# A change to a kernel

A Trainium2 kernel in raw Bass. Each change is traced through the code before it is run; then its result is given, and at the end why.

## The inputs

The reference program's inputs, by name, type and shape:

~~~text
L0_attn_x: float32 [1, 1024, 256]
L0_attn_Wq: float32 [16, 256, 16]
L0_attn_bq: float32 [16, 16]
L0_attn_Wk: float32 [16, 256, 16]
L0_attn_bk: float32 [16, 16]
L0_attn_Wv: float32 [16, 256, 16]
L0_attn_bv: float32 [16, 16]
L0_attn_Wo: float32 [256, 256]
L0_attn_bo: float32 [256]
L0_ffn_router_w: float32 [32, 256]
L0_ffn_router_b: float32 [32]
L0_ffn_gate_w: float32 [32, 192, 256]
L0_ffn_up_w: float32 [32, 192, 256]
L0_ffn_down_w: float32 [32, 256, 192]
L0_ffn_shared_gate_w: float32 [192, 256]
L0_ffn_shared_up_w: float32 [192, 256]
L0_ffn_shared_down_w: float32 [256, 192]
L1_attn_wq: float32 [256, 256]
L1_attn_wk: float32 [256, 256]
L1_attn_wv: float32 [256, 256]
L1_attn_wo: float32 [256, 256]
L1_ffn_w_norm: float32 [256]
L1_ffn_w_router: float32 [256, 32]
L1_ffn_w_gate: float32 [32, 256, 176]
L1_ffn_w_up: float32 [32, 256, 176]
L1_ffn_w_down: float32 [32, 176, 256]
L1_ffn_sw_gate: float32 [256, 704]
L1_ffn_sw_up: float32 [256, 704]
L1_ffn_sw_down: float32 [704, 256]
L1_ffn_w_shared_gate: float32 [256, 1]
~~~

## The kernel

This version passes the check below. Parts that the changes do not touch are left out, as marked.

~~~python
import numpy as np
import concourse.bass as bass
from concourse import mybir
from contextlib import ExitStack
F32 = mybir.dt.float32
BF16 = mybir.dt.bfloat16
I32 = mybir.dt.int32
U32 = mybir.dt.uint32
ALU = mybir.AluOpType
ACT = mybir.ActivationFunctionType
AX = mybir.AxisListType
P = 128
T = 1024
NT = T // P
D = 256
KD = D // P
H = 16
DH = D // H
HG = 4
NG = H // HG
CH = 512
NC = T // CH
TPC = CH // P
E = 32
K = 4
# ... lines 26 to 32 left out
Q_PARTS = (0, 0, 0, 1, 1, 1, 2)
K_PARTS = (0, 1, 2, 0, 1, 2, 0)
# ... lines 35 to 38 left out
KQ = NPROD * DH
NSH = 2
KX = KQ + NSH
GP = HG * DH
INTER = (192, 176)
SHARED = (192, 704)
HALF = P // 2
FULL = 1
SFULL = tuple(w // P for w in SHARED)
# ... lines 48 to 50 left out
TILES = (64, 32)
NROWT = K * T // P
NTILE = (NROWT + E - 1, E)
E0 = (0, NTILE[0])
NR = (E, E + 1)
RING = 4
ROW_RING = 8
OUT_RING = 4
LAG = RING - 1
# ... lines 60 to 63 left out
QT = NT // QUARTERS
ON_PE = ((2, 3, 6, 7), (6, 7))
def uses(g, ring):
    return g // ring + 1
# ... lines 68 to 75 left out
RANKS, LISTS = 0, 1
# ... lines 77 to 99 left out
RB = 3
# ... lines 101 to 157 left out
DVE_PARTS = ((0, 0), (0, 1))
POOL_PARTS = ((1, 0), (1, 1))
# ... lines 160 to 174 left out
    def step(self, ins):
        self.n += 1
        ins.then_inc(self.sem, 1)
    def wait(self, back=0):
        self.eng.wait_ge(self.sem, self.n - back)
    def until(self, n):
        self.eng.wait_ge(self.sem, n)
    def link(self, ins):
        self.step(ins)
        self.wait()
def build(nc, a, out):
    ctx = ExitStack()
    with ctx:
        sems = {}
        def S(name):
            if name not in sems:
                sems[name] = ctx.enter_context(nc.semaphore(name))
            return sems[name]
# ... lines 193 to 205 left out
        def sb(name, shape, dt=F32):
            return ctx.enter_context(nc.sbuf_tensor(name, shape, dt))
# ... lines 208 to 212 left out
        hb = sb("hb", [P, NT, D])
# ... lines 214 to 216 left out
        before = sb("before", [P, P], BF16)
        ones = sb("ones", [P, P], BF16)
# ... lines 219 to 233 left out
        V = sb("V", [P, NT, H, 32])
        w_sgu = sb("w_sgu", [P, KD, 2 * SHARED[1]])
# ... lines 236 to 239 left out
        QA = sb("QA", [P, H, T], BF16)
        KA = sb("KA", [P, H, T], BF16)
        X = sb("X", [P, 10240])
# ... lines 243 to 275 left out
        def gate_diag(x, k):
            n = (K * x + k) * P
            return diags[0][:, n:n + P] if x < PARTS else diags[1][:, k * P:(k + 1) * P]
        eact = X[:, 2048:3072].rearrange("p (r n) -> p r n", r=RING)
        esilu = X[:, 3072:4096].rearrange("p (r n) -> p r n", r=RING)
# ... lines 281 to 288 stand in the diff
        w_ex = KAf[:, 0:ROW_RING * EW].rearrange("p (r n) -> p r n", r=ROW_RING)
        w_rest = X[:, 6144:6144 + ROW_RING // 2 * D].rearrange("p (r n) -> p r n", r=ROW_RING // 2)
# ... lines 291 to 295 left out
        lane = sb("lane", [P, 1])
        token = [sb(f"token{L}", [P, TILES[L]], I32) for L in range(2)]
        row_of_slot = [sb(f"row_of_slot{L}", [P, NROWT], I32) for L in range(2)]
        row_limit = sb("row_limit", [P, 1])
        spare_row = sb("spare_row", [P, TILES[0]])
        token_less = X[:, 7168:7168 + TILES[0]]
        filler = X[:, 7232:7232 + TILES[0]]
        token_rows_i = X[:, 7424:7424 + TILES[0]].bitcast(I32)
# ... lines 304 to 332 stand in the diff
        tix = sb("tix", [P, NT, 8], U32)
        picked = sb("picked", [P, NT, E], BF16)
        gate = sb("gate", [P, NT, K])
        gall = sb("gall", [P, NT, E])
        minus, minus_up = gall[:, :, 0:8], gall[:, :, 8:16]
        gsum = sb("gsum", [P, NT])
        sgate = sb("sgate", [P, NT])
        cnt = sb("cnt", [E, 1])
# ... lines 341 to 348 left out
        texp_i = X[0:1, 7552:7552 + TILES[0]].bitcast(I32)
        ps = ctx.enter_context(nc.psum_tensor("ps", [P, 8, CH], F32))
        block = ctx.enter_context(nc.Block())
        @block.sync
        def _(sp):
# ... lines 354 to 362 left out
            def row_of(dst, name, sem):
                n = dst.shape[1]
                sp.dma_start(dst[:, :], a[name].rearrange("(o n) -> o n", o=1).broadcast_to([P, n])).then_inc(sem, 16)
            def expert_constants(L):
# ... lines 367 to 369 left out
                sp.dma_start(w_sgu[:, :, 0:n], a[f"sgu{L}"]).then_inc(S("w_shared"), 16)
# ... lines 371 to 380 left out
            sp.dma_start(bias_qkv[:, :, :], a["bqkv"]).then_inc(S("bias_qkv"), 16)
            for L in range(2):
                if L == 1:
                    sp.wait_ge(S("unit0"), UNIT_NO["proj", 1, 1] + 1)
                    attention_weights(1)
                if L == 0:
                    sp.wait_ge(S("consts"), 1)
                for x in range(NSH):
                    sp.dma_start(KA[KQ + x:KQ + x + 1, :, :], ones[:, :]).then_inc(S("k_ones"), 16)
                for m in range(KD):
                    for e in range(2):
                        g = 2 * m + e
                        for j, part in COPY_ORDER[m]:
                            dst, those = ((QA, Q_PARTS), (KA, K_PARTS))[j]
# ... lines 395 to 448 left out
                if L == 0:
                    rows_out(1)
                    sp.wait_ge(S("segments"), 1)
                def weights_in(i):
                    g = E0[L] + i
                    e = expert_of(i)
                    if i >= ROW_RING:
                        sp.wait_ge(S("e_down"), g - ROW_RING + 1)
# ... lines 457 to 461 left out
                    elif i >= ROW_RING:
                        sp.wait_ge(S("e_down"), g - ROW_RING + 2)
# ... lines 464 to 470 left out
                            rows_out(n)
                    even = weights_in(i)
# ... lines 473 to 485 stand in the diff
                    for n in range(NC if k == K - 1 else 1):
                        w = NT // (NC if k == K - 1 else 1)
                        sp.dma_start(dst[:, n * w:(n + 1) * w, :],
# ... lines 489 to 496 left out
        def _(pool):
# ... lines 498 to 501 left out
            ch.step(pool.memset(row_limit[:, :], float(T)))
            ch.step(pool.memset(spare_row[:, :], float(2 * T)))
            for t in (identf, identb, mask_q):
# ... lines 505 to 512 stand in the diff
            ch.step(pool.iota(iota_t[:, :], pattern=[[1, TILES[0]]], base=0, channel_multiplier=0,
                              allow_small_or_imprecise_dtypes=True))
            ch.step(pool.iota(iota_p[:, :], pattern=[[1, P]], base=0, channel_multiplier=0,
                              allow_small_or_imprecise_dtypes=True))
            ch.wait()
# ... lines 518 to 521 left out
            for t in (identf, identb):
                ch.step(pool.affine_select(out=t[:, :], in_=t[:, :], compare_op=ALU.not_equal, fill=1.0,
                                           base=0, pattern=[[-1, P]], channel_multiplier=1))
            ch.step(pool.affine_select(out=mask_q[:, :], in_=mask_q[:, :], compare_op=ALU.is_ge, fill=-BIG,
# ... lines 526 to 536 stand in the diff
            for L in range(2):
                if L == 1:
                    pool.wait_ge(S("e_down"), NTILE[0])
# ... lines 540 to 555 left out
                for st, (_, _, c, b) in enumerate(STEPS):
# ... lines 557 to 566 left out
                    pool.affine_select(out=block_p, in_=block_p, compare_op=ALU.is_ge, fill=0.0, base=0,
                                       pattern=[[0, HG], [1, P]], channel_multiplier=-1).then_inc(S(f"masked{L}"), 1)
                pool.wait_ge(S(f"unit{L}"), UNIT_NO["proj", 1, 1] + 1)
                f = SFULL[L]
                if L == 0:
                    pool.memset(ones_f, 1.0).then_inc(S("zero_rest"), 1)
                    pool.wait_ge(S("zero_rest"), 1)
                pool.memset(acts[L][HALF:P, f * T:(f + 1) * T], 0.0).then_inc(S("zero_rest"), 1)
                pool.memset(w_sdn[HALF:P, f, :], 0.0).then_inc(S("zero_rest"), 1)
                for x in range(2):
                    no = HALF * (1 - x)
                    pool.memset(eact[no:no + HALF, x::2, P:2 * P], 0.0).then_inc(S("zero_rest"), 1)
                def rows_in(i):
# ... lines 580 to 582 left out
                    pool.indirect_dma_start(
                        out=rows[:, g % ROW_RING, :], out_offset=None, in_=token_rows[L],
                        in_offset=bass.IndirectOffsetOnAxis(ap=row_of_slot[L][:, i:i + 1], axis=0),
# ... lines 586 to 591 stand in the diff
                        in_=erows[:, g % OUT_RING, :], in_offset=None,
                        bounds_check=K * T + SPARE * TILES[0] - 1, oob_is_err=False)\
# ... lines 594 to 626 stand in the diff
            pe.wait_ge(S("consts"), 1)
            def turn_out(tag, n):
                return S("xT_act" if n == 0 else "xT_dve"), turned(tag) + KD
            def transposes(src, ready):
                for n in range(NC):
                    pe.wait_ge(*ready[n])
                    for k in range(KD):
                        for i in range(TPC):
                            mm = pe.transpose(ps[:, KD * n + k, i * P:(i + 1) * P],
                                              src[:, TPC * n + i, k * P:(k + 1) * P], identf[:, :])
                        mm.then_inc(S("turned"), 1)
            for L in range(2):
# ... lines 639 to 819 left out
                if L == 0:
                    for j in range(NT):
                        mm = pe.matmul(ps[0:E, LISTS, 0:1], picked[:, j, :], ones[:, 0:1], start=(j == 0), stop=(j == NT - 1))
                    mm.then_inc(S("counts"), 1)
                for i in range(NT):
                    for j in range(i + 1):
                        mm = pe.matmul(ps[:, RANKS, i * E:(i + 1) * E], (ones if j < i else before)[:, :],
                                       picked[:, j, :], start=(j == 0), stop=(j == i))
                mm.then_inc(S(f"ranks{L}"), 1)
                if L == 0:
# ... lines 830 to 841 stand in the diff
                def list_tokens():
                    wide = 2 * NROWT
                    parts = token_parts
                    for q in range(QUARTERS):
# ... lines 846 to 848 left out
                        for i in range(QT * q, QT * (q + 1)):
                            for k in range(K):
                                mm = pe.matmul(ps[:, LISTS, 2 * P:2 * P + wide], at_place[:, i, k, :],
                                               parts[:, i, k, :, :].rearrange("p a n -> p (a n)"),
                                               start=(i == 0 and k == 0), stop=(i == NT - 1 and k == K - 1))
                    mm.then_inc(S("token_ps"), 1)
                actv = acts[L][:, 0:nsc * T].rearrange("p (c t) -> p c t", c=nsc)
                def shared_down(i):
# ... lines 857 to 859 left out
                    for j in range(nsc):
                        mm = pe.matmul(ps[:, shared_bank(L, i), 0:D], actv[:, j, i * P:(i + 1) * P], w_sdn[:, j, :],
                                       start=(j == 0), stop=(j == nsc - 1))
                    mm.then_inc(S("sh_down"), 1)
# ... lines 864 to 870 stand in the diff
                    for i in range(NT):
                        shared_down(i)
# ... lines 873 to 882 left out
                def e_transpose(i):
                    g = NROWT * L + i
                    r = g % ROW_RING
                    pe.wait_ge(S(f"rows_{r}"), 16 * uses(g, ROW_RING))
                    if g >= 2:
                        pe.wait_ge(S("rowsT"), g - 1)
                    for k in range(KD):
                        mm = pe.transpose(ps[:, g % 2, k * P:(k + 1) * P], rows[:, r, k * P:(k + 1) * P], identf[:, :])
                    mm.then_inc(S("e_tr"), 1)
# ... lines 892 to 905 stand in the diff
                    for m in range(UPC):
                        for k in range(KD):
                            col = (k * UPC + m) * P
                            mm = pe.matmul(ps[:, 2 + g % RING, m * P:(m + 1) * P], w_ex[:, r, col:col + P],
                                           rowsT_all[:, k, bass.ds(at, P)] if L == 0 else rowsT(L, i)[:, k, :],
                                           start=(k == 0), stop=(k == KD - 1))
                    mm.then_inc(S("e_up"), 1)
                def e_down(i):
                    g = E0[L] + i
                    r = g % ROW_RING
# ... lines 916 to 923 stand in the diff
                                   start=False, stop=True)
                    mm.then_inc(S("e_down"), 1)
                pe.wait_ge(S("dest_done"), L + 1)
                pe.wait_ge(S(f"s_act{L}"), nsc * NC)
                if L == 0:
                    pe.wait_ge(S("segments"), 1)
                places_of = {}
# ... lines 931 to 935 left out
                for i in range(NTILE[L] + LAG):
                    if i < NTILE[L]:
                        load_place(i + 1)
                        while turned_to <= min(turn_before(i), NROWT - 1):
                            e_transpose(turned_to)
                            turned_to += 1
# ... lines 942 to 949 stand in the diff
                        e_down(i - LAG)
                for i in range(TPC if L == 1 else NT, NT):
                    shared_down(i)
                if L == 0:
                    for x, i in enumerate(ON_PE[0]):
                        pe.matmul(ps[:, 2 + x, 0:D], identf[:, :], shout[:, i, :], start=True, stop=False)
                for k in range(K):
                    pe.wait_ge(S("gate_diag"), K * len(ON_PE[0]) * L + len(ON_PE[L]) * (k + 1))
# ... lines 958 to 964 stand in the diff
        @block.scalar
        def _(act):
            for L in range(2):
                def xT_copy():
                    for k in range(KD):
                        act.wait_ge(S("turned"), NC * turned(f"a{L}") + k + 1)
                        nc.scalar.activation(xT[:, k, 0:CH], ps[:, k, :], ACT.Copy).then_inc(S("xT_act"), 1)
                def turn_copy(x):
                    n = UNIT_NO[x]
                    act.wait_ge(S(f"unit{L}"), n + 1)
                    if L == 0 and x[0] == "yT":
                        ins = nc.scalar.activation(xT[:, 0, CH:T], ps[:, n % RB, :], ACT.Identity, bias=bias_qkv[:, 2, 0:1])
                    else:
                        ins = nc.scalar.activation(xT[:, 0, CH:T], ps[:, n % RB, :], ACT.Copy)
                    ins.then_inc(S(f"turn_act{L}"), 1)
# ... lines 980 to 982 left out
                if L == 1:
                    act.wait_ge(S("summed0"), 1)
                    act.wait_ge(S("planes_ps"), len(ON_PE[0]))
                    nc.scalar.activation(V[:, :, :, DH + 1:].rearrange("p t h d -> p (t h) d"),
                                         empty[:, 0:1].rearrange("p (a b) -> p a b", a=1)
                                         .broadcast_to([P, NT * H, 32 - DH - 1]), ACT.Copy).then_inc(S("v_pad"), 1)
# ... lines 989 to 1094 left out
                def shared_silu(u):
# ... lines 1096 to 1101 left out
                    else:
                        ins = nc.scalar.activation(ssilu[HALF:HALF + srest, q % 2, :], ps[0:srest, up_bank(L, u, 0), :],
                                                   ACT.Silu)
                    ins.then_inc(S("s_silu"), 1)
                def token_hi():
# ... lines 1107 to 1110 left out
                    for i in range(NT):
                        for k in range(K):
                            ins = nc.scalar.activation(parts[:, i, k, 0, :], (in_tile if L == 0 else onehot)[:, i, k, :],
                                                       ACT.Copy, scale=float(i * P + (k - K) * T))
                        ins.then_inc(S("token_hi"), 1)
# ... lines 1116 to 1119 left out
                if L == 0:
                    norm(TPC, xn[:, TPC, 0:D], xres[:, TPC, :])
                    norm(TPC + 1, xn[:, TPC + 1, 0:D], xres[:, TPC + 1, :])
# ... lines 1123 to 1129 stand in the diff
                    for i in range(TPC, NT):
                        norm(i, hb[:, i, :], xres[:, i, :])
# ... lines 1132 to 1136 left out
                    nc.scalar.activation(sgate[:, :], lg[:, :, E], ACT.Tanh, scale=0.5).then_inc(S("sgate"), 1)
# ... lines 1138 to 1184 left out
        def _(dve):
# ... lines 1186 to 1231 left out
            for L in range(2):
# ... lines 1233 to 1324 left out
                def add_output(c):
                    t0, t1 = TPC * c, TPC * (c + 1)
                    scales(t0, t1)
                    def stats_in(i):
                        ins = v.bn_stats(stats[:, i, :], xres[:, i, :])
                        if i % 2 == 1:
                            ins.then_inc(S(f"unit_out{L}"), 1)
# ... lines 1332 to 1343 left out
                def pick(c):
                    t0, t1 = TPC * c, TPC * (c + 1)
                    tiles = range(t0, t1)
                    dve.wait_ge(*out_of(("logits", c, 0)))
                    for i in tiles:
                        ch.step(v.max(top[:, i, :], lg[:, i, 0:E]))
                    ch.wait()
                    for i in tiles:
# ... lines 1352 to 1364 stand in the diff
                                        ALU.add).then_inc(S(f"picked{L}"), 1)
                def out_of(x):
# ... lines 1367 to 1434 left out
                    shared_mult(3)
                    shared_mult(5)
# ... lines 1437 to 1447 stand in the diff
                         .then_inc(S("less_top1"), 1)
                def gates():
                    dve.wait_ge(S(f"gate_exp{L}"), 1 + L)
                    ch.link(v.tensor_reduce(gsum[:, :], gate[:, :, :] if L == 0 else gall[:, :, :], AX.X, ALU.add))
                    ch.link(v.reciprocal(gsum[:, :], gsum[:, :]))
                    if L == 0:
                        ch.link(v.tensor_scalar(gsum[:, :], gsum[:, :], 1.8, None, ALU.mult))
                    v.tensor_tensor(xn[:, :, GATES_AT:W], gate[:, :, :],
                                    gsum[:, :].rearrange("p (t o) -> p t o", o=1).broadcast_to([P, NT, K]), ALU.mult)\
                     .then_inc(S("gates"), 1)
                    dve.wait_ge(S("gates"), L + 1)
# ... lines 1459 to 1465 stand in the diff
                    ch.step(v.tensor_scalar(sgate[:, :], sgate[:, :], 1.0, 0.5, ALU.add, ALU.mult))
                dve.wait_ge(S(f"ranks{L}"), 1)
# ... lines 1468 to 1478 stand in the diff
                    ch.step(v.tensor_scalar(dest[:, :, :], rank, CAP - 0.5, SKIP, ALU.is_gt, ALU.mult))
                    ch.link(v.tensor_scalar(tbeg[:, :], iota_e[:, :], -float(CAP), None, ALU.mult))
                    ch.link(v.tensor_tensor(dest[:, :, :], dest[:, :, :], rank, ALU.add))
                    ins = v.tensor_tensor(dest[:, :, :], dest[:, :, :],
                                          tbeg[:, :].rearrange("p (o e) -> p o e", o=1).broadcast_to([P, NT, E]), ALU.add)
                ins.then_inc(S("dest_done"), 1)
# ... lines 1485 to 1490 left out
                def token_lo(q):
                    those = slice(QT * q, QT * (q + 1))
                    v.tensor_scalar(parts[:, those, :, 1, :], (in_tile if L == 0 else onehot)[:, those, :, :],
                                    lane[:, 0:1], None, ALU.mult).then_inc(S("token_lo"), 1)
                def at_places(q):
                    for i in range(QT * q, QT * (q + 1)):
                        for k in range(K):
                            ins = v.tensor_scalar(at_place[:, i, k, :], iota_p[:, :], place[:, i, k:k + 1], None, ALU.is_equal)
                    ins.then_inc(S("at_place"), 1)
                def tokens():
                    n = NROWT
                    less, fill, token_row = token_less[:, 0:n], filler[:, 0:n], token_rows_i[:, 0:n]
                    dve.wait_ge(S("token_ps"), L + 1)
                    ch.link(v.tensor_copy(fill, ps[:, LISTS, 2 * P + n:2 * P + 2 * n]))
                    v.tensor_tensor(less, ps[:, LISTS, 2 * P:2 * P + n], fill, ALU.add).then_inc(S("less"), 1)
                    dve.wait_ge(S("less"), L + 1)
                    if L == 0:
                        ch.link(v.tensor_scalar(token_row, less, float(K * T), None, ALU.add))
                        v.tensor_scalar(row_of_slot[0][:, :], token_row, T - 1, None, ALU.bitwise_and).then_inc(S("tokens"), 1)
                    else:
# ... lines 1511 to 1550 stand in the diff
                    ch.link(v.tensor_scalar(tile_i, slot_i, 7, None, ALU.arith_shift_right))
                    ch.step(v.tensor_copy(place, place_i))
                    ch.link(v.tensor_copy(tile_no, tile_i))
                    v.tensor_tensor(in_tile, iota_t[:, 0:NROWT].rearrange("p (a b n) -> p a b n", a=1, b=1)
                                    .broadcast_to([P, NT, K, NROWT]),
                                    tile_no.rearrange("p t (k o) -> p t k o", o=1).broadcast_to([P, NT, K, NROWT]),
                                    ALU.is_equal).then_inc(S("in_tile"), 1)
# ... lines 1558 to 1567 left out
                else:
# ... lines 1569 to 1579 left out
                    def gated(tiles):
                        for i in tiles:
                            dve.wait_ge(S("sh_down"), NT + i + 1)
                            v.scalar_tensor_tensor(shout[:, i, :], ps[:, shared_bank(L, i), 0:D], sgate[:, i:i + 1], hb[:, i, :],
                                                   ALU.mult, ALU.add).then_inc(S("sh_sb"), 1)
                    gated(range(TPC))
                def e_mult(i):
# ... lines 1587 to 1589 left out
                    if g >= RING:
                        dve.wait_ge(S("e_down"), g - RING + 1)
# ... lines 1592 to 1594 left out
                    at = HALF * (g % 2)
                    v.tensor_tensor(eact[at:at + erest, r, P:2 * P], ps[up, 2 + r, 2 * P:3 * P],
                                    esilu[up, r, P:2 * P], ALU.mult).then_inc(S("e_act"), 1)
                def e_out(i):
                    g = E0[L] + i
# ... lines 1600 to 1621 stand in the diff
                            ins.then_inc(S("summed0"), 1)
                        else:
                            ch.step(ins)
# ... lines 1625 to 1654 left out
                scales(0, NT)
                if L == 0:
                    add_scaled(range(NT), summed,
                               lambda i: ch.step(v.bn_stats(stats[:, i, :], xres[:, i, :])))
                    owe(False, 0, NT)
                    scales(0, NT)
                else:
                    ch.link(shift_of(0, NT))
                    v.tensor_tensor(shift[:, :], shift[:, :], owed[:, :], ALU.add).then_inc(S("scaled"), 1)
                    for i in range(NT):
                        dve.wait_ge(S("normed"), NORMED["sum1"] + i + 1)
                        v.tensor_tensor(xres[:, i, :], xres[:, i, :], shout[:, i, :], ALU.add).then_inc(S("final"), 1)
# ... lines 1667 to 1689 left out
        fill = [(0, 0)] * (gate.ndim - 1) + [(0, HALF - (gate.shape[-1] - n))]
# ... lines 1691 to 1720 left out
~~~

## The check

Each version is built for the chip and then run in the instruction-level simulator with its race detector on. The run must end, and the outputs must be finite and agree with the reference within bounds. A version can fail by a data race, a semaphore race, a deadlock, NaN or inf, wrong values, a read of memory that it has not written, or a refusal by the build. The simulator fills memory that was never written with NaN and refuses most reads of bytes that still belong to an earlier tile. The race detector takes semaphore waits and drains, with what follows from them, as order. Queue order serves between TensorE's matmuls and transposes, except in the row-tile case below; on another engine it does not order a compute instruction's write after an earlier compute instruction's read, whatever the distance. It also counts as data races, when nothing orders them, two engines on one PSUM bank and 32-partition quadrant, reads included; two matmuls from different row tiles of one tiling mode into one bank and quadrant; and two Pool instructions in which different Q7 cores both read or both write the same 16 partitions, the cores being counted from each operand's start partition. A wait on an engine's compute instruction covers its earlier compute instructions. Most reads of SBUF or PSUM bytes last written under another tensor's name are refused, padding included.

## Change 1, to the kernel above

~~~diff
--- before.py
+++ after.py
@@ -281,8 +281,8 @@
         ssilu = X[:, 3072:4096].rearrange("p (r n) -> p r n", r=2)
         shout = X[:, 4096:6144].rearrange("p (t n) -> p t n", t=NT)
         Vall = V[:, :, :, :].rearrange("p a b c -> p (a b c)")
-        sums = [t.rearrange("p (t n) -> p t n", t=NT) for t in
-                (Vall[:, 2048:4096], X[:, 8192:10240], Vall[:, 0:2048], X[:, 6144:8192])]
+        sums = [[t.rearrange("p (t n) -> p t n", t=NT) for t in (Vall[:, 2048:4096], X[:, 8192:10240], Vall[:, 0:2048], last)]
+                for last in (hb[:, :, :].rearrange("p t n -> p (t n)"), X[:, 6144:8192])]
         onehot = X[:, 8192:9216].rearrange("p (t k e) -> p t k e", t=NT, k=K)
         prod = X[:, 9216:10240].rearrange("p (t k e) -> p t k e", t=NT, k=K)
         Vf = V[:, :, :, :].rearrange("p a b c -> p (a b c)")
@@ -304,29 +304,28 @@
         iota_e = sb("iota_e", [P, E])
         iota_t = sb("iota_t", [P, TILES[0]])
         iota_p = sb("iota_p", [P, P], BF16)
-        seg = X[:, 1024:1280].rearrange("p (a n) -> p a n", a=4)
-        seg_of = X[0:E, 1280:1536].rearrange("p (a n) -> p a n", a=4)
+        seg = X[:, 1024:1216].rearrange("p (a n) -> p a n", a=3)
+        seg_of = X[0:E, 1280:1472].rearrange("p (a n) -> p a n", a=3)
         ones_f = X[:, 1536:1664]
-        less_T = X[0:NROWT, 1664:1792]
-        row_tile = X[:, 1792:1856]
-        row_tile_is = X[0:NROWT, 1856:1920]
+        list_parts = X[0:NROWT, 1664:1792].bitcast(BF16).rearrange("p (a n) -> p a n", a=2)
+        row_at = X[:, 1792:1856]
         in_seg = X[:, 1920:1984]
         upto_c = X[0:E, 1984:1984 + E]
         seg_row = X[:, 7616:7680]
         seg_at = X[0:1, 7680:7744].bitcast(I32)
-        in_plane = X[0:1, 7824:8016].rearrange("o (k m x) -> o k m x", k=K - 1, x=OUT_RING)
-        plane_f = X[0:1, 8016:8028].rearrange("o (k x) -> o k x", x=OUT_RING)
-        plane_rows = X[0:1, 8028:8040].bitcast(I32)
-        span = X[0:E, 7744:7746]
-        span_i = X[0:E, 7746:7748].bitcast(I32)
-        span_t = X[0:E, 7748:7750]
+        used = X[0:1, 7824:7888]
+        used_f = X[0:1, 7888:7888 + OUT_RING]
+        used_rows = X[0:1, 7892:7892 + OUT_RING].bitcast(I32)
+        list_i = X[0:NROWT, 7904:8032].bitcast(I32)
+        list_halves = X[0:NROWT, 8032:8160].bitcast(I32)
+        row_list = w_sgu[:, :, :].rearrange("p k n -> p (k n)")[0:2, 0:K * T // 2].bitcast(BF16)
+        seg_i = X[0:E, 7746:7747].bitcast(I32)
+        row_from = X[0:E, 7748:7749]
         seg_n = X[0:E, 7750:7751]
         row_end = X[0:E, 7751:7752]
-        seg_range = X[0:E, 7752:7754]
-        tile_less = X[0:E, 7754:7755]
+        seg_range = X[0:E, 7752:7755]
         is_seg = X[0:E, 7756:7820]
-        upto = sb("upto", [E, E], BF16)
-        since = sb("since", [E, 2, E], BF16)
+        upto = sb("upto", [E, 2, E], BF16)
         upto_n = sb("upto_n", [E, 2 * E], BF16)
         lg = sb("lg", [P, NT, E + 1])
         top = sb("top", [P, NT, 8])
@@ -473,13 +472,12 @@
                 if L == 0:
                     sp.wait_ge(S("segments"), 2)
                     sp.wait_ge(S("e_tr"), NROWT)
-                for k, dst in enumerate(sums):
-                    if L == 0 and k < K - 1:
-                        those = [sp.value_load(plane_rows[0:1, at:at + 1], min_val=16, max_val=16 * uses(NTILE[0] - 1, OUT_RING))
-                                 for at in range(k * OUT_RING, (k + 1) * OUT_RING)]
-                        for x in range(OUT_RING):
-                            sp.wait_ge(S(f"written_{x}"), those[x])
-                    else:
+                    those = [sp.value_load(used_rows[0:1, x:x + 1], min_val=16, max_val=16 * uses(NTILE[0] - 1, OUT_RING))
+                             for x in range(OUT_RING)]
+                    for x in range(OUT_RING):
+                        sp.wait_ge(S(f"written_{x}"), those[x])
+                for k, dst in enumerate(sums[L]):
+                    if L == 1:
                         for x in range(OUT_RING):
                             g = E0[L] + NTILE[L] - K + k - x
                             sp.wait_ge(S(f"written_{g % OUT_RING}"), 16 * uses(g, OUT_RING))
@@ -505,8 +503,7 @@
                 ch.step(pool.memset(t[:, :], 0.0))
             for t in (before, ones):
                 ch.step(pool.memset(t[:, :], 1.0))
-            ch.step(pool.memset(upto[:, :], 1.0))
-            ch.step(pool.memset(since[:, :, :], 1.0))
+            ch.step(pool.memset(upto[:, :, :], 1.0))
             ch.step(pool.memset(minus, -float(E)))
             ch.step(pool.iota(iota_e[:, :], pattern=[[-1, E]], base=0, channel_multiplier=0,
                               allow_small_or_imprecise_dtypes=True))
@@ -526,11 +523,9 @@
                                        base=0, pattern=[[-1, P]], channel_multiplier=1))
             ch.step(pool.affine_select(out=before[:, :], in_=before[:, :], compare_op=ALU.is_ge, fill=0.0,
                                        base=-1, pattern=[[1, P]], channel_multiplier=-1))
-            ch.step(pool.affine_select(out=upto[:, :], in_=upto[:, :], compare_op=ALU.is_ge, fill=0.0,
-                                       base=-1, pattern=[[1, E]], channel_multiplier=-1))
             for x in range(2):
-                ch.step(pool.affine_select(out=since[:, x, :], in_=since[:, x, :], compare_op=ALU.is_ge, fill=0.0,
-                                           base=-x, pattern=[[-1, E]], channel_multiplier=1))
+                ch.step(pool.affine_select(out=upto[:, x, :], in_=upto[:, x, :], compare_op=ALU.is_ge, fill=0.0,
+                                           base=x - 1, pattern=[[1, E]], channel_multiplier=-1))
             ch.wait()
             pool.memset(empty[:, 0:1], 0.0).then_inc(S("consts"), 1)
             pool.wait_ge(S("consts"), 1)
@@ -586,6 +581,8 @@
                         bounds_check=T - 1, oob_is_err=False).then_inc(S(f"rows_{g % ROW_RING}"), 16)
                 def rows_to_outs(i):
                     g = E0[L] + i
+                    if L == 0:
+                        pool.wait_ge(S("e_token"), g + 1)
                     pool.wait_ge(S("e_sb"), g + 1)
                     pool.indirect_dma_start(
                         out=outs[L], out_offset=bass.IndirectOffsetOnAxis(ap=token[L][:, i:i + 1], axis=0),
@@ -594,33 +591,35 @@
                         .then_inc(S(f"written_{g % OUT_RING}"), 16)
                 if L == 0:
                     pool.wait_ge(S("span"), 1)
-                    ch.link(pool.tensor_copy(span_t, span_i))
-                    ch.link(pool.tensor_tensor(seg_n, span_t[:, 1:2], span_t[:, 0:1], ALU.subtract))
-                    ch.link(pool.tensor_scalar(seg_n, seg_n, 0.0, 1.0, ALU.max, ALU.add))
-                    pool.tensor_scalar(upto_n[:, :], since[:, :, :].rearrange("p a e -> p (a e)"), seg_n, None, ALU.mult)\
+                    ch.link(pool.tensor_copy(seg_n, seg_i))
+                    pool.tensor_scalar(upto_n[:, :], upto[:, :, :].rearrange("p a e -> p (a e)"), seg_n, None, ALU.mult)\
                         .then_inc(S("upto"), 1)
-                    ch.step(pool.tensor_tensor(row_end, span[:, 0:1], cnt[:, :], ALU.add))
                     pool.wait_ge(S("seg_range"), 1)
-                    ch.link(pool.tensor_scalar(seg_range, seg_range, -1.0, float(NTILE[0]), ALU.mult, ALU.add))
-                    ch.step(pool.tensor_tensor(tile_less, span_t[:, 0:1], seg_range[:, 0:1], ALU.subtract))
-                    ch.step(pool.tensor_scalar(is_seg, iota_t[0:E, :], seg_range[:, 0:1], None, ALU.is_ge))
-                    ch.link(pool.tensor_scalar(seg_of[:, 0, :], iota_t[0:E, :], seg_range[:, 1:2], None, ALU.is_lt))
+                    ch.step(pool.tensor_scalar(row_from, seg_range[:, 1:2], float(-P), seg_range[:, 0:1], ALU.mult, ALU.add))
+                    ch.step(pool.tensor_tensor(row_end, seg_range[:, 0:1], cnt[:, :], ALU.add))
+                    ch.step(pool.tensor_scalar(is_seg, iota_t[0:E, :], seg_range[:, 1:2], None, ALU.is_ge))
+                    ch.link(pool.tensor_scalar(seg_of[:, 0, :], iota_t[0:E, :], seg_range[:, 2:3], None, ALU.is_lt))
                     ch.link(pool.tensor_tensor(is_seg, is_seg, seg_of[:, 0, :], ALU.mult))
-                    for x, one in enumerate((span[:, 0:1], row_end, tile_less)):
+                    for x, one in enumerate((row_from, row_end)):
                         ch.step(pool.tensor_scalar(seg_of[:, x, :], is_seg, one, None, ALU.mult))
                     ch.wait()
-                    pool.tensor_scalar(seg_of[:, 3, :], is_seg, lane[0:E, 0:1], None, ALU.mult).then_inc(S("seg_of"), 1)
+                    pool.tensor_scalar(seg_of[:, 2, :], is_seg, lane[0:E, 0:1], None, ALU.mult).then_inc(S("seg_of"), 1)
                 pool.wait_ge(S("tokens"), L + 1)
                 pool.wait_ge(S("rows_out"), 16 * NC * (L + 1))
                 for i in range(ROWS_EARLY):
                     rows_in(i)
+                if L == 0:
+                    pool.wait_ge(S("lists_in"), 1)
+                    for x in range(2):
+                        pool.dma_start(row_list[x:x + 1, :].rearrange("o (t n) -> o t n", t=NROWT), list_parts[:, x, :])\
+                            .then_inc(S("row_list"), 16)
                 if L == 1:
                     pool.wait_ge(S("outs_zero"), 16 * K)
                 for i in range(NTILE[L]):
                     if i + ROWS_EARLY < NROWT:
                         rows_in(i + ROWS_EARLY)
-                    if i == 0:
-                        pool.wait_ge(S("places"), L + 1)
+                    if L == 1 and i == 0:
+                        pool.wait_ge(S("places"), 1)
                     rows_to_outs(i)
         @block.tensor
         def _(pe):
@@ -830,12 +829,12 @@
                     pe.wait_ge(S("upto"), 1)
                     pe.wait_ge(S("zero_rest"), 1)
                     pe.matmul(ps[:, LISTS, E:2 * E], ones_f[0:E, :], upto_c, start=True, stop=True)
-                    pe.matmul(ps[0:E, LISTS, 2 * E:2 * E + 1], upto_c, ones_f[0:E, 0:1], start=True, stop=True)\
+                    pe.matmul(ps[0:E, 6, 0:1], upto_c, ones_f[0:E, 0:1], start=True, stop=True)\
                       .then_inc(S("begins"), 1)
                     shared_up(2, (1,))
                     pe.wait_ge(S("upto"), 2)
                     for x in range(2):
-                        mm = pe.matmul(ps[0:E, LISTS, 2 * E + 1 + x:2 * E + 2 + x], upto_n[:, E * x:E * (x + 1)], ones[0:E, 0:1],
+                        mm = pe.matmul(ps[0:E, 6, 1 + x:2 + x], upto_n[:, E * x:E * (x + 1)], ones[0:E, 0:1],
                                        start=True, stop=True)
                     mm.then_inc(S("begins"), 1)
                     shared_up(3)
@@ -864,7 +863,7 @@
                 if L == 0:
                     pe.wait_ge(S("seg_of"), 1)
                     pe.wait_ge(S("dest_done"), 1)
-                    pe.matmul(ps[:, RANKS, 0:4 * TILES[0]], ones_f[0:E, :], seg_of.rearrange("p a n -> p (a n)"),
+                    pe.matmul(ps[:, RANKS, 0:3 * TILES[0]], ones_f[0:E, :], seg_of.rearrange("p a n -> p (a n)"),
                               start=True, stop=True).then_inc(S("seg_ps"), 1)
                     list_tokens()
                     pe.wait_ge(S("zero_rest"), 1 + 4)
@@ -892,14 +891,16 @@
                 def turn_list():
                     pe.wait_ge(S("less"), 1)
                     pe.transpose(ps[0:NROWT, 7, 0:P], token_less[:, 0:NROWT], identf[:, :]).then_inc(S("lists_ps"), 1)
-                def spread_list():
-                    pe.wait_ge(S("lists_in"), 2)
-                    pe.matmul(ps[:, 7, P:P + TILES[0]], less_T, row_tile_is, start=True, stop=True).then_inc(S("lists_ps"), 1)
+                def row_ids(i):
+                    if i == 0:
+                        pe.wait_ge(S("row_list"), 32)
+                    pe.matmul(ps[:, 6 + i % 2, D:D + 1], row_list[0:2, bass.ds(places_of.pop(i), P)], ones[0:2, 0:1],
+                              start=True, stop=True)
                 def e_up(i):
                     g = E0[L] + i
                     r = g % ROW_RING
                     pe.wait_ge(S("rowsT"), NROWT * L + rows_before(i))
-                    at = places_of.pop(i) if L == 0 else None
+                    at = places_of[i] if L == 0 else None
                     pe.wait_ge(S(f"w_{r}"), 32 * uses(g, ROW_RING))
                     if g >= RING:
                         pe.wait_ge(S("e_act"), 2 * (g - RING + 1))
@@ -916,8 +917,8 @@
                     pe.wait_ge(S("e_act"), 2 * g + 2)
                     if g >= 2:
                         pe.wait_ge(S("e_sb"), g - 1)
-                    if g == 1:
-                        pe.wait_ge(S("places"), 1)
+                    if L == 0:
+                        row_ids(i)
                     pe.matmul(ps[:, 6 + g % 2, 0:D], eact[:, g % RING, 0:P], w_ex[:, r, KD * UPC * P:EW],
                               start=True, stop=False)
                     mm = pe.matmul(ps[:, 6 + g % 2, 0:D], eact[:, g % RING, P:2 * P], w_rest[:, r // 2, :],
@@ -942,8 +943,8 @@
                         if L == 0 and i == 2:
                             pe.wait_ge(S("sh_sb"), NT)
                         e_up(i)
-                    if L == 0 and i < 2:
-                        (turn_list, spread_list)[i]()
+                    if L == 0 and i == 0:
+                        turn_list()
                     if L == 1 and i == LAG:
                         pe.wait_ge(S("sh_sb"), NT + TPC)
                     if i >= LAG:
@@ -958,7 +959,7 @@
                     for x, i in enumerate(ON_PE[L]):
                         if x == 0 or k == K - 1:
                             pe.wait_ge(S(f"sum_in_{k}_{i // TPC if k == K - 1 else 0}"), 16 * (L + 1))
-                        mm = pe.matmul(ps[:, 2 + x, 0:D], gate_diag(x, k), sums[k][:, i, :],
+                        mm = pe.matmul(ps[:, 2 + x, 0:D], gate_diag(x, k), sums[L][k][:, i, :],
                                        start=(k == 0 and L == 1), stop=(k == K - 1))
                         if k == K - 1:
                             mm.then_inc(S("planes_ps"), 1)
@@ -1123,7 +1124,7 @@
                     turn_copy(("fT", 1, 0))
                     shared_silu(2)
                     act.wait_ge(S("begins"), 2)
-                    nc.scalar.activation(seg_range, ps[0:E, LISTS, 2 * E + 1:2 * E + 3], ACT.Copy).then_inc(S("seg_range"), 1)
+                    nc.scalar.activation(seg_range, ps[0:E, 6, 0:3], ACT.Copy).then_inc(S("seg_range"), 1)
                     shared_silu(3)
                     token_hi()
                 else:
@@ -1352,13 +1353,14 @@
                         ch.step(v.max_index(tix[:, i, :], top[:, i, :], lg[:, i, 0:E]))
                     ch.wait()
                     ch.link(v.tensor_scalar(minus[:, t0:t1, 0:K], tix[:, t0:t1, 0:K], -1.0, None, ALU.mult))
-                    for i in tiles:
-                        ch.step(v.max(minus_up[:, i, :], minus[:, i, :]))
-                    ch.wait()
+                    if L == 1:
+                        for i in tiles:
+                            ch.step(v.max(minus_up[:, i, :], minus[:, i, :]))
+                        ch.wait()
                     ch.link(v.tensor_tensor(
                         onehot[:, t0:t1],
                         iota_e[:, :].rearrange("p (a b e) -> p a b e", a=1, b=1).broadcast_to([P, TPC, K, E]),
-                        minus_up[:, t0:t1, 0:K].rearrange("p t (k o) -> p t k o", o=1).broadcast_to([P, TPC, K, E]),
+                        (minus, minus_up)[L][:, t0:t1, 0:K].rearrange("p t (k o) -> p t k o", o=1).broadcast_to([P, TPC, K, E]),
                         ALU.is_equal))
                     with nc.allow_low_precision(reason="zeros and ones"):
                         v.tensor_reduce(picked[:, t0:t1, :], onehot[:, t0:t1].rearrange("p t k e -> p t e k"), AX.X,
@@ -1437,11 +1439,12 @@
                 take_unit(("logits", 1, 0))
                 pick(1)
                 def top_less():
-                    ch.link(v.tensor_tensor(prod[:, :, :, :], onehot[:, :, :, :],
-                                            lg[:, :, 0:E].rearrange("p t (o e) -> p t o e", o=1)
-                                            .broadcast_to([P, NT, K, E]), ALU.mult))
-                    ch.link(v.tensor_reduce(gate[:, :, :], prod[:, :, :, :], AX.X, ALU.add))
-                    ins = v.tensor_tensor(gate[:, :, :], gate[:, :, :], top[:, :, 0:1].broadcast_to([P, NT, K]), ALU.subtract)
+                    if L == 1:
+                        ch.link(v.tensor_tensor(prod[:, :, :, :], onehot[:, :, :, :],
+                                                lg[:, :, 0:E].rearrange("p t (o e) -> p t o e", o=1)
+                                                .broadcast_to([P, NT, K, E]), ALU.mult))
+                        ch.link(v.tensor_reduce(gate[:, :, :], prod[:, :, :, :], AX.X, ALU.add))
+                    ins = v.tensor_tensor(gate[:, :, :], top[:, :, 0:K] if L == 0 else gate[:, :, :], top[:, :, 0:1].broadcast_to([P, NT, K]), ALU.subtract)
                     ins.then_inc(S(f"less_top{L}"), 1)
                     if L == 1:
                         v.tensor_tensor(gall[:, :, :], lg[:, :, 0:E], top[:, :, 0:1].broadcast_to([P, NT, E]), ALU.subtract)\
@@ -1459,7 +1462,9 @@
                 if L == 0:
                     dve.wait_ge(S("counts"), 1)
                     ch.link(v.tensor_copy(cnt[:, :], ps[0:E, LISTS, 0:1]))
-                    v.tensor_scalar(upto_c, upto[:, :], cnt[:, 0:1], None, ALU.mult).then_inc(S("upto"), 1)
+                    v.tensor_scalar(upto_c, upto[:, 0, :], cnt[:, 0:1], None, ALU.mult).then_inc(S("upto"), 1)
+                    ch.link(v.tensor_scalar(seg_i, cnt[:, :], float(P - 1), None, ALU.add))
+                    v.tensor_scalar(seg_i, seg_i, 7, None, ALU.arith_shift_right).then_inc(S("span"), 1)
                 else:
                     shared_mult(4)
                     dve.wait_ge(S("sgate"), 1)
@@ -1468,11 +1473,7 @@
                 rank = ps[:, RANKS, 0:NT * E].rearrange("p (t e) -> p t e", t=NT)
                 if L == 0:
                     dve.wait_ge(S("begins"), 1)
-                    ch.step(v.tensor_copy(span[:, 0:1], ps[0:E, LISTS, 2 * E:2 * E + 1]))
                     ch.link(v.tensor_copy(tbeg[:, :], ps[:, LISTS, E:2 * E]))
-                    ch.link(v.scalar_tensor_tensor(span[:, 1:2], span[:, 0:1], -1.0, cnt[:, :], ALU.add, ALU.add))
-                    ch.link(v.tensor_copy(span_i, span))
-                    v.tensor_scalar(span_i, span_i, 7, None, ALU.arith_shift_right).then_inc(S("span"), 1)
                     ins = v.tensor_tensor(dest[:, :, :], rank,
                                           tbeg[:, :].rearrange("p (o e) -> p o e", o=1).broadcast_to([P, NT, E]), ALU.add)
                 else:
@@ -1511,40 +1512,35 @@
                         ch.link(v.scalar_tensor_tensor(fill, less, 0.0, spare_row[:, 0:n], ALU.is_equal, ALU.mult))
                         v.scalar_tensor_tensor(token[L][:, 0:n], less, float(K * T), fill, ALU.add, ALU.add)\
                          .then_inc(S("places"), 1)
-                        dve.wait_ge(S("places"), 2)
+                        dve.wait_ge(S("places"), 1)
                         ch.step(v.tensor_scalar(token_row, token[L][:, 0:n], T - 1, None, ALU.bitwise_and))
                         ch.link(v.tensor_scalar(fill, less, 0.0, row_limit[:, 0:1], ALU.is_equal, ALU.mult))
                         v.tensor_tensor(row_of_slot[L][:, :], token_row, fill, ALU.add).then_inc(S("tokens"), 1)
                 def segments():
                     dve.wait_ge(S("seg_ps"), 1)
-                    ch.link(v.tensor_copy(seg.rearrange("p a n -> p (a n)"), ps[:, RANKS, 0:4 * TILES[0]]))
-                    ch.step(v.tensor_copy(texp_i[:, :], seg[0:1, 3, :]))
-                    ch.link(v.tensor_tensor(row_tile, seg[:, 2, :], iota_t[:, :], ALU.add))
-                    v.tensor_scalar(seg_at, row_tile[0:1, :], float(P), float((NROWT - 1) * P), ALU.mult, ALU.min)\
-                     .then_inc(S("segments"), 1)
-                def plane_counts():
-                    ch.step(v.memset(seg[0:1, 3, NTILE[0]:], float(E)))
-                    ch.wait()
-                    for k in range(K - 1):
-                        ch.step(v.tensor_scalar(in_plane[:, k, :, :].rearrange("o m x -> o (m x)"), seg[0:1, 3, :],
-                                                float(E - K + k) + 0.5, 16.0, ALU.is_le, ALU.mult))
-                    ch.wait()
-                    ch.link(v.tensor_reduce(plane_f, in_plane.rearrange("o k m x -> o k x m"), AX.X, ALU.add))
-                    v.tensor_copy(plane_rows, plane_f.rearrange("o k x -> o (k x)")).then_inc(S("segments"), 1)
+                    ch.link(v.tensor_copy(seg.rearrange("p a n -> p (a n)"), ps[:, RANKS, 0:3 * TILES[0]]))
+                    ch.step(v.tensor_copy(texp_i[:, :], seg[0:1, 2, :]))
+                    ch.link(v.scalar_tensor_tensor(row_at, iota_t[:, :], float(P), seg[:, 0, :], ALU.mult, ALU.add))
+                    v.tensor_scalar(seg_at, row_at[0:1, :], float((NROWT - 1) * P), None, ALU.min).then_inc(S("segments"), 1)
+                def used_segments():
+                    ch.link(v.tensor_scalar(used, seg[0:1, 1, :], 0.0, 16.0, ALU.is_gt, ALU.mult))
+                    ch.link(v.tensor_reduce(used_f, used.rearrange("o (m x) -> o x m", x=OUT_RING), AX.X, ALU.add))
+                    v.tensor_copy(used_rows, used_f).then_inc(S("segments"), 1)
                 def places():
-                    v.tensor_scalar(row_tile_is, row_tile[0:NROWT, :], lane[0:NROWT, 0:1], None, ALU.is_equal)\
-                     .then_inc(S("lists_in"), 1)
-                    ch.link(v.tensor_scalar(seg_row, row_tile, float(P), lane[:, 0:1], ALU.mult, ALU.add))
-                    ch.step(v.tensor_tensor(in_seg, seg_row, seg[:, 0, :], ALU.is_ge))
+                    ch.link(v.tensor_scalar(seg_row, row_at, float((NROWT - 1) * P), lane[:, 0:1], ALU.min, ALU.add))
+                    ch.step(v.tensor_tensor(in_seg, seg_row, row_at, ALU.is_ge))
                     ch.link(v.tensor_tensor(seg_row, seg_row, seg[:, 1, :], ALU.is_lt))
                     ch.link(v.tensor_tensor(in_seg, in_seg, seg_row, ALU.mult))
-                    ch.link(v.scalar_tensor_tensor(filler, in_seg, 0.0, spare_row[:, :], ALU.is_equal, ALU.mult))
+                    ch.link(v.tensor_scalar(seg_row, spare_row[:, :], float(K * T), None, ALU.add))
+                    ch.link(v.scalar_tensor_tensor(filler, in_seg, 0.0, seg_row, ALU.is_equal, ALU.mult))
                     dve.wait_ge(S("lists_ps"), 1)
-                    v.tensor_copy(less_T, ps[0:NROWT, 7, 0:P]).then_inc(S("lists_in"), 1)
-                    dve.wait_ge(S("lists_ps"), 2)
-                    ch.link(v.tensor_tensor(seg_row, ps[:, 7, P:P + TILES[0]], in_seg, ALU.mult))
-                    v.scalar_tensor_tensor(token[0][:, :], seg_row, float(K * T), filler, ALU.add, ALU.add)\
-                     .then_inc(S("places"), 1)
+                    ch.link(v.tensor_scalar(list_i, ps[0:NROWT, 7, 0:P], float(K * T), None, ALU.add))
+                    for x, bits in enumerate((K * T - HALF, HALF - 1)):
+                        ch.link(v.tensor_scalar(list_halves, list_i, bits, None, ALU.bitwise_and))
+                        ins = v.tensor_copy(list_parts[:, x, :], list_halves)
+                        if x == 0:
+                            ch.link(ins)
+                    ins.then_inc(S("lists_in"), 1)
                 if L == 0:
                     ch.link(v.tensor_copy(slot_i, slot[:, :, :]))
                     ch.step(v.tensor_scalar(place_i, slot_i, P - 1, None, ALU.bitwise_and))
@@ -1600,22 +1596,26 @@
                     dve.wait_ge(S("e_down"), g + 1)
                     if g >= OUT_RING:
                         dve.wait_ge(S(f"written_{g % OUT_RING}"), 16 * uses(g - OUT_RING, OUT_RING))
+                    if L == 0:
+                        v.scalar_tensor_tensor(token[0][:, i:i + 1], ps[:, 6 + i % 2, D:D + 1], in_seg[:, i:i + 1],
+                                               filler[:, i:i + 1], ALU.mult, ALU.add).then_inc(S("e_token"), 1)
                     v.tensor_copy(erows[:, g % OUT_RING, :], ps[:, 6 + g % 2, 0:D]).then_inc(S("e_sb"), 1)
                 for i in range(NTILE[L] + LAG):
                     if L == 0 and i == ROW_RING:
-                        plane_counts()
+                        used_segments()
                     if i < NTILE[L]:
                         e_mult(i)
+                    if i == NTILE[L] + LAG - 2:
+                        gates()
                     if i >= LAG:
                         e_out(i - LAG)
-                gates()
                 added = {}
                 def add_plane(k, tiles):
                     dve.wait_ge(S(f"sum_in_{k}_{tiles[0] // TPC if k == K - 1 else 0}"), 16 * (L + 1))
                     for i in tiles:
                         if i in added:
                             ch.until(added[i])
-                        ins = v.scalar_tensor_tensor(shout[:, i, :], sums[k][:, i, :],
+                        ins = v.scalar_tensor_tensor(shout[:, i, :], sums[L][k][:, i, :],
                                                      xn[:, i, GATES_AT + k:GATES_AT + k + 1], shout[:, i, :],
                                                      ALU.mult, ALU.add)
                         if L == 0 and (k, i) == (K - 2, on_dve[-1]):
~~~

### Trace

1. Hunks in order.
- `sums` becomes one list per layer. Layer 0's last plane lands in `hb`, layer 1's stays in `X[:, 6144:8192]`.
- Views in X are recut: `seg`, `seg_of`, `list_parts`, `row_at`, `used*`, `list_i`, `list_halves`, `seg_i`, `row_from`. `row_list` lies in `w_sgu`. `upto` becomes [E,2,E] and `since` goes.
- SP: in layer 0 all planes wait for `used_rows` counts on `written_x`. The full wait remains for L == 1 only.
- Pool constants: two `affine_select` on `upto`.
- Pool: an `e_token` wait, new segment arithmetic, two `row_list` DMAs, and `places` for layer 1 only.
- PE: begins in bank 6, a 192-column segment matmul, `row_ids` in column D of banks 6/7, and `spread_list` gone.
- ACT: `seg_range` reads bank 6, columns 0:3.
- DVE: no sort in layer 0, gates from `top`, `seg_i` early, `used_segments`, split lists, per-tile `token`, `gates()` moved up.

2. Segment arithmetic. `upto[:,0]` keeps col > row and `upto[:,1]` keeps col >= row. With `seg_n = (cnt+127)>>7` the matmuls give first segment b and end e. `row_from = begin - 128*b`, so `row_at = 128*n + row_from = begin + 128*(n-b)`. The total is at most (4096+32*127)/128, so 63 = `NTILE[0]`. Since begin <= 128*b, segment n needs row tiles 0..n, and a start past 3968 is clipped. In `places`, lane plus the clipped start is tested against the unclipped `row_at` and `row_end`, so clipped windows mask the earlier rows. Unused n has `row_end` = 0 and masks everything; it occurs only at n >= 32. The values hold.

3. Column ranges. `used` 7824:7888, `used_f` 7888:7892, `used_rows` 7892:7896, `list_i` 7904:8032 and `list_halves` 8032:8160 are disjoint. `seg_range` 7752:7755 ends before `is_seg` at 7756. `seg` ends at 1216 and `seg_of` at 1472. `row_list` needs 2048 fp32 columns of the 2816 in `w_sgu`. No overlap.

4. List values. `list_i` = less + 4096, in 0..4095 for real rows. The masks are 4032 and 63, together 4095. Each half has six significant bits and is exact in bf16. `row_ids` sums both through K=2 ones. `list_parts[:,0]` is linked before `list_halves` is rewritten, and `lists_in` follows the second copy. PE waits `row_list` 32, the full count of both DMAs, as the Trainium skill's DMA page requires. The DMA pairs a [1,32,128] destination with a [32,128] source. The element counts agree; whether the builder takes the shapes is not printed.

5. Does `row_ids` break bank 6/7? It uses start=True, then `e_down` uses start=True on columns 0:D. The skill's PSUM page says such a start clears bits and leaves data outside the output, so column D survives. PE waits `e_sb` g-1, and the DVE copy that raises it follows the `e_token` read. Bank 7's list read precedes `lists_in`, hence `row_list`, hence `e_down(1)`. Closed by `pe.wait_ge(S("row_list"), 32)`. The earlier users of bank 6 around `begins` are left out.

6. `e_token`: in0 is the only PSUM tensor, and `in_seg`, `filler` are SBUF and linked. DVE raises it, then `e_sb`; Pool waits both at g+1 before it reads column i. Later writers of `in_seg` are not visible, and `diags` is defined in left-out lines, so the effect of the earlier `gates()` on it cannot be checked. `gates()` runs at i = 64 of 0..65; it waits `gate_exp0`, and no printed line makes that depend on the last two `e_out`.

7. Deadlock at the start? Pool now waits `lists_in` after `ROWS_EARLY` rows. PE reaches `turn_list()` at i = 0 after the transposes for tile 0. Formerly Pool waited for `places`, which needed PE at i = 1 with one more row. If the need grows one row per tile, the balance is the same; `turn_before` is left out.

8. `upto`: DVE raises it, then finishes `span`; Pool raises it only after waiting `span`. The first increment is always DVE's. Closed.

9. Sorting. `minus` feeds `onehot` directly in layer 0, so plane k is the k-th largest. `top[:, :, 0:K]` has the same order, so gates and planes match. Planes now end together, which is why SP waits for all used segments.

10. Used counts. `used` is 16 where `row_end > 0`. Slot x counts n = 4m+x, at least 8 and at most 16 per slot, so the bounds 16..256 hold. DVE waits `written` before it reuses a slot of `erows`, so a later DMA cannot fill an earlier count. Masked tiles write `K*T + spare`, beyond the rows read. `hb` as destination leaves `filler` and `w_rest` alone while tail tiles run. A later norm into `hb` needs the new `xres`, which needs the plane sum.

11. What else rested on the removed full wait? Before, at k = 3, SP waited `written` for g = 62, 61, 60, 59. That implied `e_down(62)`, so all PE reads of `w_ex` were over. Now, with say 48 used segments, the counts are 12*16 per slot and reach only g = 47. `weights_in(62)` adds `e_down` >= 62-8+1 = 55, and possibly 56 by the other branch. Nothing printed orders SP after tiles 56..62.

12. SP's next acts: it issues the sum DMAs, then enters L = 1. The wait there is `S("unit0")`, `UNIT_NO["proj", 1, 1] + 1`, met long before the experts. Then `attention_weights(1)`, then `sp.dma_start(KA[KQ + x:KQ + x + 1, :, :], ones[:, :])`. Its `consts` wait is for L == 0 only.

13. Is that memory live? `w_ex = KAf[:, 0:ROW_RING * EW]` lies in the KA view by its name. EW holds `KD*UPC*P` plus a D-wide block; with three 128-column units that is 768+256 = 1024, times 8 = 8192 fp32 columns. KA is 16*1024 bf16 = 8192 fp32 columns. The ones row covers every column of its partition, and `e_up` and `e_down` read all partitions of `w_ex[:, r, ...]`. So the DMA writes bytes that PE still reads for g = 56..62 and that SP's own weight DMAs for those tiles write. The skill's DMA page states that two DMAs on one queue are not ordered either.

14. Could something close it? Pool has `pool.wait_ge(S("e_down"), NTILE[0])` at L == 1, but SP has no such printed line. The body of `attention_weights` and lines 489 to 496 are left out. A wait there would close it; none is printed. A load with all 63 segments used would hide it, but that needs nearly every expert's count to be just above a multiple of 128.

15. Similar for `w_sgu`: `row_list` is read until `row_ids(62)`, and what layer 1's `w_sgu` load waits for is left out. A wait written only for the end of the layer-0 shared projections would not cover it.

16. Weighing. Arithmetic, lists and PSUM use hold. The dropped wait on the last writes leaves SP free to refill KA while tail tiles use it as `w_ex`, an overlap unordered by any printed line. The row-list in `w_sgu` is a second such place. The forecast is a data race, with the reserve that hidden waits may close both.

Verdict before the run: it fails with a data race (chance of passing: 36 in 100).

### Result

The version failed with a data race.

~~~text
RaceCondition: Single-core race (core 0)
WRITE(KA) without proper synchronization with prior op READ(KA) which is PE instruction #1581, but this WRITE is only synchronized with PE instructions through #1580. The current op is SDMA packets on HWDGE queue of SP (qSPDynamicHW) engines 0,1,2,3,4,5,6,7,8,9,10,11,12,13,14,15 (#222 on engine 0).
Prior Instruction I-6414 :  PE Matmult out=[dt.float32@ps_set+2560:[[4096, 128], [1, 128]]] in=[dt.float32@QA_set:R[PE_tmp_6412][[8192, 128], [1, 128]], dt.float32@KA_set+3072:[[8192, 128], [1, 128]]] start_tensor_calc=True stop_tensor_calc=False tile_size=(128, 128) tile_position=(0, 0) 
Current Instruction I-1484 :  SP DMACopy out=[dt.bfloat16@KA_set+1835008:[[16384, 1], [128, 128], [1, 128]]] in=[dt.bfloat16@ones_set:[[128, 128], [1, 1], [1, 128]]] queue=qSPDynamicHW mode=Copy oob_is_err=True cce_op=AluOpType.bypass single_packet=False ant_dge_precooked=False  update:S[k_ones]+=16
~~~

## Trying a fix

Steps 11 to 13 found this. PE #1581 reads `KA` at 3072, slot 3 of `w_ex`, output bank 5: `e_up(59)`. #1580 ends at `e_down(55)`, count 56 of `weights_in(62)`. SP's `k_ones` write needs waits through tile 62, placed before every layer-1 load.

~~~diff
--- before.py
+++ after.py
@@ -382,4 +382,6 @@
                 if L == 1:
                     sp.wait_ge(S("unit0"), UNIT_NO["proj", 1, 1] + 1)
+                    for g in range(NTILE[0] - OUT_RING, NTILE[0]):
+                        sp.wait_ge(S(f"written_{g % OUT_RING}"), 16 * uses(g, OUT_RING))
                     attention_weights(1)
                 if L == 0:
~~~

Tiles 59 to 62 cover all four `written` semaphores at 16 * 15 or 16 * 16. Each write follows `e_sb`, hence `e_down`, so PE's reads of `w_ex` and `row_list` are over, as are the DMA reads of `erows`. The plane loads still start on the used counts, and the tail needs nothing later from SP, so no deadlock is expected. A `w_sgu` load issued in layer 0, or a buffer reused without SP in between, remains a risk. Chance of passing: 74 in 100.

The patched version passed the check.

The run confirms that waiting through tile 62 cures this race; the patched version was not run on a chip. It also orders SP after the output writes, which the message did not ask for, and gives up overlapping `attention_weights(1)` with tail tiles. The count 56 of `weights_in(62)` rests on a branch that is partly left out. "placed before every layer-1 load" guesses at left-out lines: where the `w_sgu` refill is issued is not printed. The check reported no race there with the patch in place, but whether the new waits or left-out ones give that order cannot be read.

## Why change 1 failed

The rule is the check's: a DMA write needs an order after PE's reads of the same bytes, under whichever view they are read. Before the change, the layer-0 wait for the last plane covered g = 62 and so gave SP that order.

On a chip nothing orders the pair either. Yet tile 59 was unused in this run, since its `written` count would have covered it, and `filler` sends its rows to spare places. A late weight DMA landing over the ones row could spoil layer 1, since the DMA page gives two DMAs no order. Value damage is therefore unclear, not run.

The trace in hindsight. The forecast was right, and steps 11 to 13 decided it. The message's 3072 = 3*1024 agrees with the guessed EW of 1024. The result answers step 14's doubt: no hidden wait protects this pair. Steps 7, 14 and 15 rested on left-out lines. Step 15's `w_sgu` refill is named by no message; the patched version passed, but the lines that order that refill are not printed. Step 13 did not follow that step 10's masked tiles discard what the ones could spoil.

To carry over. When a change narrows a completion wait to the work that matters for the result, list every later access that the old full wait also ordered, on that queue or on engines that wait for it, and follow aliased views such as `w_ex` in `KA`.
